# Semaphore-synchronised two-layer GNN kernel: ordering of the Pool engine's index staging across the three gather passes

A Trainium2 kernel in raw Bass, reviewed for correctness before it was run.

## The reference

~~~python
import numpy as np
import jax
import jax.numpy as jnp
def _softmax(x, axis=-1):
    return jax.nn.softmax(x, axis=axis)
def _gelu(x):
    return jax.nn.gelu(x, approximate=True)
def _silu(x):
    return jax.nn.silu(x)
def _sigmoid(x):
    return jax.nn.sigmoid(x)
def _layernorm(x, axis=-1, eps=1e-05):
    m = jnp.mean(x, axis=axis, keepdims=True)
    v = jnp.var(x, axis=axis, keepdims=True)
    return (x - m) / jnp.sqrt(v + eps)
def _scatter_add(tgt, idx, src, axis=0):
    return tgt.at[idx].add(src)
def _segment_sum(src, seg, n):
    return jax.ops.segment_sum(src, seg, n)
kernel_name = 'mk_gnn_resnorm_d2_gnn_r8_f2ce4d'
def setup_inputs(seed: int=0):
    np.random.seed(seed)
    _w = jnp.asarray
    def _rec_inputs():
        import jax
        import jax.numpy as jnp
        _gk = jax.random.key(seed)
        x = -0.0006008 + 1.001 * jax.random.normal(jax.random.fold_in(_gk, 1), (12500, 128), jnp.float32)
        src = jax.random.randint(jax.random.fold_in(_gk, 2), (200000,), 0, 12500, jnp.int32)
        dst = jnp.minimum((12500 * jax.random.uniform(jax.random.fold_in(_gk, 3), (200000,)) ** 2.0).astype(jnp.int32), 99999)
        _o = jnp.argsort(dst, stable=True)
        src = src[_o]
        dst = dst[_o]
        edge_type_16 = jax.random.randint(jax.random.fold_in(_gk, 12), (200000,), 0, 16, jnp.int32)
        return (x, src, dst, edge_type_16)
    x, src, dst, edge_type_16 = _rec_inputs()
    def _L0_gnn_setup():
        import jax, jax.numpy as jnp
        import numpy as np
        N_NODES = 2500
        N_EDGES = 80000
        HID = 128
        N_LAYERS = 2
        NEG_SLOPE = 0.1
        def _leaky(v):
            return jnp.where(v >= 0, v, NEG_SLOPE * v)
        key = jax.random.key(seed)
        ks = jax.random.split(key, 8)
        s = 1.0 / np.sqrt(HID)
        x = jax.random.normal(ks[0], (N_NODES, HID), dtype=jnp.float32)
        enc_w = jax.random.uniform(ks[1], (HID, HID), minval=-s, maxval=s, dtype=jnp.float32)
        enc_b = jax.random.uniform(ks[2], (HID,), minval=-s, maxval=s, dtype=jnp.float32)
        lin_l_w = jax.random.uniform(ks[3], (N_LAYERS, HID, HID), minval=-s, maxval=s, dtype=jnp.float32)
        lin_l_b = jax.random.uniform(ks[4], (N_LAYERS, HID), minval=-s, maxval=s, dtype=jnp.float32)
        lin_r_w = jax.random.uniform(ks[5], (N_LAYERS, HID, HID), minval=-s, maxval=s, dtype=jnp.float32)
        edge_index = jax.random.randint(ks[6], (2, N_EDGES), 0, N_NODES, dtype=jnp.int64)
        return {'x': x, 'enc_w': enc_w, 'enc_b': enc_b, 'lin_l_w': lin_l_w, 'lin_l_b': lin_l_b, 'lin_r_w': lin_r_w, 'edge_index': edge_index}
    _L0_gnn_all = _L0_gnn_setup()
    _L0_gnn_in = {k: v for k, v in _L0_gnn_all.items() if k in ('enc_w', 'enc_b', 'lin_l_w', 'lin_l_b', 'lin_r_w')}
    del _L0_gnn_all
    def _L1_gnn_setup():
        import jax, jax.numpy as jnp
        import numpy as np
        NUM_NODES = 12500
        NUM_EDGES = 80000
        IN_DIM = 128
        OUT_DIM = 128
        NUM_REL = 16
        key = jax.random.key(seed)
        k1, k2, k3, k4, k5 = jax.random.split(key, 5)
        x = jax.random.normal(k1, (NUM_NODES, IN_DIM), dtype=jnp.float32)
        edge_index = jax.random.randint(k2, (2, NUM_EDGES), 0, NUM_NODES, dtype=jnp.int64)
        edge_types = jax.random.randint(k3, (NUM_EDGES,), 0, NUM_REL, dtype=jnp.int64)
        rw_bound = float(np.sqrt(6.0 / (IN_DIM * OUT_DIM + NUM_REL)))
        relation_weights = jax.random.uniform(k4, (NUM_REL, IN_DIM, OUT_DIM), dtype=jnp.float32, minval=-rw_bound, maxval=rw_bound)
        sw_bound = float(np.sqrt(6.0 / (IN_DIM + OUT_DIM)))
        self_weight = jax.random.uniform(k5, (IN_DIM, OUT_DIM), dtype=jnp.float32, minval=-sw_bound, maxval=sw_bound)
        bias = jnp.zeros((OUT_DIM,), dtype=jnp.float32)
        return {'x': x, 'edge_index': edge_index, 'edge_types': edge_types, 'relation_weights': relation_weights, 'self_weight': self_weight, 'bias': bias}
    _L1_gnn_all = _L1_gnn_setup()
    _L1_gnn_in = {k: v for k, v in _L1_gnn_all.items() if k in ('relation_weights', 'self_weight', 'bias')}
    del _L1_gnn_all
    return {'x': x, 'src': src, 'dst': dst, 'edge_type_16': edge_type_16, 'L0_gnn_enc_w': _L0_gnn_in['enc_w'], 'L0_gnn_enc_b': _L0_gnn_in['enc_b'], 'L0_gnn_lin_l_w': _L0_gnn_in['lin_l_w'], 'L0_gnn_lin_l_b': _L0_gnn_in['lin_l_b'], 'L0_gnn_lin_r_w': _L0_gnn_in['lin_r_w'], 'L1_gnn_relation_weights': _L1_gnn_in['relation_weights'], 'L1_gnn_self_weight': _L1_gnn_in['self_weight'], 'L1_gnn_bias': _L1_gnn_in['bias']}
def reference(x, src, dst, edge_type_16, L0_gnn_enc_w, L0_gnn_enc_b, L0_gnn_lin_l_w, L0_gnn_lin_l_b, L0_gnn_lin_r_w, L1_gnn_relation_weights, L1_gnn_self_weight, L1_gnn_bias):
    import jax
    import jax.numpy as jnp
    def _L0_gnn_ref(x, enc_w, enc_b, lin_l_w, lin_l_b, lin_r_w, edge_index):
        import jax, jax.numpy as jnp
        import numpy as np
        N_NODES = 2500
        N_EDGES = 80000
        HID = 128
        N_LAYERS = 2
        NEG_SLOPE = 0.1
        def _leaky(v):
            return jnp.where(v >= 0, v, NEG_SLOPE * v)
        src, dst = (edge_index[0], edge_index[1])
        n = x.shape[0]
        deg = jax.ops.segment_sum(jnp.ones((src.shape[0],), x.dtype), dst, num_segments=n)
        inv_deg = (1.0 / jnp.maximum(deg, 1.0))[:, None]
        h = _leaky(x @ enc_w + enc_b)
        for l in range(N_LAYERS):
            msg = h[src]
            agg = jax.ops.segment_sum(msg, dst, num_segments=n) * inv_deg
            h = _leaky(agg @ lin_l_w[l] + lin_l_b[l] + h @ lin_r_w[l])
        return h
    def _L1_gnn_ref(x, edge_index, edge_types, relation_weights, self_weight, bias):
        import jax, jax.numpy as jnp
        import numpy as np
        NUM_NODES = 12500
        NUM_EDGES = 80000
        IN_DIM = 128
        OUT_DIM = 128
        NUM_REL = 16
        num_nodes = x.shape[0]
        self_msg = x @ self_weight
        transformed = jnp.einsum('ni,rio->rno', x, relation_weights)
        src = edge_index[0]
        dst = edge_index[1]
        msgs = transformed[edge_types, src]
        neighbor_msg = jax.ops.segment_sum(msgs, dst, num_segments=num_nodes)
        return jax.nn.relu(self_msg + neighbor_msg + bias)
    edge_index = jnp.stack([src, dst])
    x = _layernorm(x + _L0_gnn_ref(x, L0_gnn_enc_w, L0_gnn_enc_b, L0_gnn_lin_l_w, L0_gnn_lin_l_b, L0_gnn_lin_r_w, edge_index), axis=-1)
    x = _layernorm(x + _L1_gnn_ref(x, edge_index, edge_type_16, L1_gnn_relation_weights, L1_gnn_self_weight, L1_gnn_bias), axis=-1)
    return x
_drawn_inputs = setup_inputs
def setup_inputs(seed=0):
    import zlib
    import numpy as np
    out = dict(_drawn_inputs(seed))
    spreads = {'L1_gnn_bias': (0.0, 0.1)}
    factors = {'L0_gnn_enc_b': 5.78}
    for name, (base, spread) in spreads.items():
        noise = np.random.default_rng([zlib.crc32(name.encode()), seed]).standard_normal(out[name].shape)
        drawn = base * np.exp(spread * noise) if base else spread * noise
        out[name] = jnp.asarray(drawn.astype(out[name].dtype))
    for name, factor in factors.items():
        out[name] = (out[name] * factor).astype(out[name].dtype)
    return out
~~~

## The kernel before

This version failed with a data race:

~~~text
RaceCondition: Single-core race (core 0)
WRITE(idx_stage0) without proper synchronization with prior op WRITE(idx_stage0) which is Pool instruction #1675, but this WRITE is only synchronized with Pool instructions through #1658.
Prior Instruction I-377 :  PL TensorCopy out=[dt.int32@idx_stage0_set:[[16, 128], [1, 16]]] in=[dt.int32@row_idx_set:R[Pool_tmp_382][[1664, 128], [1, 16]]]  update:S[idx_staged0]++1
Current Instruction I-405 :  PL TensorCopy wait:S[table_ready1]>=784 out=[dt.int32@idx_stage0_set:[[16, 128], [1, 16]]] in=[dt.int32@row_idx_set:[[1664, 128], [1, 16]]]  update:S[idx_staged1]++1
~~~

~~~python
from contextlib import ExitStack
import concourse.bass as bass
from concourse import mybir
def kernel_body(nc, x, src, dst, etype, enc_w, enc_b, lin_l_w, lin_l_b, lin_r_w, rel_w, self_w, bias, out):
    F32 = mybir.dt.float32
    I32 = mybir.dt.int32
    ALU = mybir.AluOpType
    ACT = mybir.ActivationFunctionType
    X_AXIS = mybir.AxisListType.X
    ds = bass.ds
    P = 128
    N, D = x.shape
    E = src.shape[0]
    R = rel_w.shape[0]
    EPS = 1e-5
    SLOPE = 0.1
    CI = 2
    CH = CI * P
    NCH = -(-N // CH)
    NPAD = NCH * CH
    LAST = N - (NCH - 1) * CH
    W = 128
    MAX_WINDOWS = NPAD // W
    G = 4
    SLOTS = 4
    BT = G * SLOTS
    NB = 2 * -(-E // (2 * BT * P))
    EC = -(-(NB + 1) * BT // P)
    NG = EC * P // G
    GC = P // G
    FULL_C = E // (P * P)
    REM_T = (E - FULL_C * P * P) // P
    REM_E = E % P
    PAD_DST = 65536.0
    TB = 512 // D
    NT = R // TB
    assert D == P and E >= P and NPAD < 32768 and NT == 4 and N > CH and LAST > P
    h_table = [nc.dram_tensor(f"h_table{l}", (NPAD, D), F32).ap() for l in range(2)]
    rel_table = nc.dram_tensor("rel_table", (NPAD * R, D), F32).ap()
    t_idx_dram = nc.dram_tensor("t_idx_dram", (P, EC * P), I32).ap()
    group_range = nc.dram_tensor("group_range", (2, NG), F32).ap()
    h_rows_v = [t.rearrange("(c i p) f -> c p i f", i=CI, p=P) for t in h_table]
    rel_rows_v = rel_table.rearrange("(c i p r) f -> c i p (r f)", i=CI, p=P, r=R)
    x_v = x[0:(NCH - 1) * CH, :].rearrange("(c i p) f -> c p i f", i=CI, p=P)
    out_v = out[0:(NCH - 1) * CH, :].rearrange("(c i p) f -> c p i f", i=CI, p=P)
    TAIL = (NCH - 1) * CH
    ctx = ExitStack()
    with ctx:
        def sb(name, shape, dt=F32):
            return ctx.enter_context(nc.sbuf_tensor(name, shape, dt))
        def pb(name, shape):
            return ctx.enter_context(nc.psum_tensor(name, shape, F32))
        def sem(name):
            return ctx.enter_context(nc.semaphore(name))
        agg = sb("agg", [P, NPAD])
        hT = sb("hT", [P, NPAD])
        deg = sb("deg", [P, NPAD])
        rel_dst = sb("rel_dst", [P, EC * P])
        row_idx = sb("row_idx", [P, EC * P], I32)
        idx_stage = [sb(f"idx_stage{i}", [P, BT], I32) for i in range(2)]
        rows_in = [sb(f"rows_in{s}", [P, G, D]) for s in range(SLOTS)]
        onehot = [sb(f"onehot{i}", [P, G, W]) for i in range(2)]
        win_off = sb("win_off", [P, MAX_WINDOWS])
        base_row = sb("base_row", [1, NG], I32)
        nwin_i = sb("nwin_i", [P, 1], I32)
        done_row = sb("done_row", [1, P + 1], I32)
        x_in = sb("x_in", [P, CI, D])
        xT = sb("xT", [P, CH])
        aggn = xT
        hb = sb("hb", [P, CH])
        hs = sb("hs", [P, CH])
        y = hb[:].rearrange("p (i f) -> p i f", i=CI)
        yn = sb("yn", [P, CI, D])
        bn = sb("bn", [P, CI, 6])
        mv = sb("mv", [P, CI, 2])
        rstd = sb("rstd", [P, CI])
        std = sb("std", [P, CI])
        t_rows = sb("t_rows", [P, CI, R * D])
        h_rows = t_rows[:, 0, 0:CI * D].rearrange("p (i f) -> p i f", i=CI)
        w_enc = t_rows[:, 1, 0:D]
        o_rows = yn
        w_l = sb("w_l", [P, 2, D])
        w_r = sb("w_r", [P, 2, D])
        w_rel = sb("w_rel", [P, R * D])
        w_self = sb("w_self", [P, D])
        b_enc = sb("b_enc", [P, 1])
        b_l = sb("b_l", [P, 2])
        bias_bc = sb("bias_bc", [P, D])
        ident = sb("ident", [P, P])
        one = sb("one", [P, 1])
        zero = sb("zero", [P, 1])
        iota_i = rows_in[0][:, 0, :].bitcast(I32)
        win_i = rows_in[0][:, 1, 0:MAX_WINDOWS].bitcast(I32)
        bat_i = rows_in[0][:, 2, 0:NG // SLOTS].bitcast(I32)
        ET = EC * P
        ints, src_i, typ_i = (deg[:, k * ET:(k + 1) * ET].bitcast(I32) for k in range(3))
        dst_f, src_f, typ_f, masked = (agg[:, k * ET:(k + 1) * ET] for k in range(4))
        tile_range = rows_in[2][:, 0, 0:2 * EC].rearrange("p (j c) -> p j c", j=2)
        grp_range = rows_in[2][0:EC, 1, 0:2 * GC].rearrange("p (j g) -> p j g", j=2)
        range_bc = agg[:, 4 * ET:4 * ET + 2 * NG].rearrange("p (j g) -> p j g", j=2)
        base_f = agg[:, 4 * ET + 2 * NG:4 * ET + 3 * NG]
        assert NPAD >= 5 * ET + 3 * NG
        small = sb("small", [P, 4])
        bat_pen = rows_in[1][:, 0, 0:NG // SLOTS]
        bat_min = rows_in[1][:, 1, 0:NG // SLOTS]
        done_f = rows_in[1][0:1, 2, :]
        t_idx = agg[:, 4 * ET + 3 * NG:5 * ET + 3 * NG].bitcast(I32)
        ps_sum = [pb(f"ps_sum{i}", [P, 2, W]) for i in range(2)]
        ps_iota = pb("ps_iota", [P, W])
        ps_h = pb("ps_h", [P, CH])
        ps_rows = pb("ps_rows", [P, CI, D])
        ps_x = pb("ps_x", [P, CH])
        ps_t = [pb(f"ps_t{i}", [P, 512]) for i in range(2)]
        weights_in = sem("weights_in")
        edges_padded = sem("edges_padded")
        src_in, dst_in, typ_in = sem("src_in"), sem("dst_in"), sem("typ_in")
        consts_made = sem("consts_made")
        ident_zeroed = sem("ident_zeroed")
        setup_chain = sem("setup_chain")
        ranges_ready = sem("ranges_ready")
        ranges_turned = sem("ranges_turned")
        groups_ready = sem("groups_ready")
        groups_out = sem("groups_out")
        groups_in = sem("groups_in")
        lists_ready = sem("lists_ready")
        list_turned = sem("list_turned")
        list_taken = sem("list_taken")
        t_idx_out, t_idx_in = sem("t_idx_out"), sem("t_idx_in")
        batmin_ready = sem("batmin_ready")
        batmin_turned = sem("batmin_turned")
        steering_ready = sem("steering_ready")
        table_ready = [sem(f"table_ready{p}") for p in range(3)]
        idx_staged = [sem(f"idx_staged{p}") for p in range(3)]
        gathered = [[sem(f"gathered{p}_{s}") for s in range(SLOTS)] for p in range(3)]
        onehot_ready = [sem(f"onehot_ready{p}") for p in range(3)]
        group_summed = [sem(f"group_summed{p}") for p in range(3)]
        agg_updated = [sem(f"agg_updated{p}") for p in range(3)]
        deg_updated = sem("deg_updated")
        x_loaded = {n: sem(f"x_loaded{n}") for n in (0, 2)}
        x_turned = sem("x_turned")
        xT_ready = {n: sem(f"xT_ready{n}") for n in (0, 2)}
        aggn_ready = {n: sem(f"aggn_ready{n}") for n in (1, 2, 3)}
        h_summed = {n: sem(f"h_summed{n}") for n in (0, 1, 2)}
        h_biased = {n: sem(f"h_biased{n}") for n in (0, 1, 2)}
        h_ready = {n: sem(f"h_ready{n}") for n in (0, 1, 2)}
        rows_turned = {n: sem(f"rows_turned{n}") for n in (0, 1, 2, 3)}
        rows_ready = {n: sem(f"rows_ready{n}") for n in (0, 1, 3)}
        hT_ready = {n: sem(f"hT_ready{n}") for n in (0, 1)}
        node_chain = {n: sem(f"node_chain{n}") for n in (1, 2, 3)}
        y_ready = sem("y_ready")
        var_ready = {n: sem(f"var_ready{n}") for n in (2, 3)}
        std_ready = {n: sem(f"std_ready{n}") for n in (2, 3)}
        yn_ready = sem("yn_ready")
        yn_turned = sem("yn_turned")
        x1_kept = sem("x1_kept")
        block_summed = sem("block_summed")
        blocks_act = sem("blocks_act")
        blocks_dve = sem("blocks_dve")
        t_rows_free = [sem(f"t_rows_free{i}") for i in range(CI)]
        out_stored = sem("out_stored")
        held = sem("held")
        table = [h_table[0], h_table[1], rel_table]
        def held_wait(eng, signal, value):
            eng.wait_ge(signal, value)
            eng.sem_inc(held, 1)
        block = ctx.enter_context(nc.Block())
        @block.sync
        def _(sp):
            sp.wait_ge(edges_padded, 1)
            for vec, buf, arrived in ((dst, ints, dst_in), (src, src_i, src_in), (etype, typ_i, typ_in)):
                v = buf.rearrange("p (c e) -> p c e", e=P)
                if FULL_C:
                    sp.dma_start(v[:, 0:FULL_C, :], vec[0:FULL_C * P * P].rearrange("(c p e) -> p c e", p=P, e=P)
                                 ).then_inc(arrived, 16)
                if REM_T:
                    sp.dma_start(v[0:REM_T, FULL_C, :], vec[FULL_C * P * P:(E // P) * P].rearrange("(p e) -> p e", e=P)
                                 ).then_inc(arrived, 16)
                if REM_E:
                    sp.dma_start(v[REM_T:REM_T + 1, FULL_C, 0:REM_E],
                                 vec[(E // P) * P:E].rearrange("(p e) -> p e", p=1)).then_inc(arrived, 16)
            sp.dma_start(x_in[:], x_v[0]).then_inc(x_loaded[0], 16)
            def enc_load(c):
                held_wait(sp, x_turned, c)
                sp.dma_start(x_in[:], x_v[c]).then_inc(x_loaded[0], 16)
            def store_h(n, c):
                held_wait(sp, rows_ready[n], c + 1)
                sp.dma_start(h_rows_v[n][c], h_rows[:]).then_inc(table_ready[n], 16)
            sp.wait_ge(groups_ready, 1)
            sp.dma_start(group_range.rearrange("j (c g) -> c j g", g=GC), grp_range).then_inc(groups_out, 16)
            sp.wait_ge(groups_out, 16)
            sp.dma_start(range_bc[:], group_range.partition_broadcast(P)).then_inc(groups_in, 16)
            sp.wait_ge(list_taken, 3 * EC)
            sp.dma_start(t_idx_dram, t_idx[:]).then_inc(t_idx_out, 16)
            with sp.Fori(1, NCH - 1) as c:
                enc_load(c)
                store_h(0, c - 1)
            sp.wait_ge(x_turned, NCH - 1)
            sp.dma_start(x_in[:, 0, :], x[TAIL:TAIL + P, :]).then_inc(x_loaded[0], 16)
            sp.dma_start(x_in[0:LAST - P, 1, :], x[TAIL + P:N, :]).then_inc(x_loaded[0], 16)
            store_h(0, NCH - 2)
            store_h(0, NCH - 1)
            with sp.Fori(0, NCH) as c:
                store_h(1, c)
            sp.dma_start(x_in[:], x_v[0]).then_inc(x_loaded[2], 16)
            def store_table(c):
                for i in range(CI):
                    held_wait(sp, blocks_act, 4 * c + 2 * i + 2)
                    held_wait(sp, blocks_dve, 6 * c + 3 * i + 2)
                    sp.dma_start(rel_rows_v[c][i], t_rows[:, i, :]).then_inc(t_rows_free[i], 16)
            with sp.Fori(0, NCH - 2) as c:
                held_wait(sp, y_ready, c + 1)
                sp.dma_start(x_in[:], x_v[c + 1]).then_inc(x_loaded[2], 16)
                store_table(c)
            sp.wait_ge(y_ready, NCH - 1)
            sp.dma_start(x_in[:, 0, :], x[TAIL:TAIL + P, :]).then_inc(x_loaded[2], 16)
            sp.dma_start(x_in[0:LAST - P, 1, :], x[TAIL + P:N, :]).then_inc(x_loaded[2], 16)
            store_table(NCH - 2)
            store_table(NCH - 1)
            with sp.Fori(0, NCH - 1) as c:
                held_wait(sp, rows_ready[3], c + 1)
                sp.dma_start(out_v[c], o_rows[:]).then_inc(out_stored, 16)
            sp.wait_ge(rows_ready[3], NCH)
            sp.dma_start(out[TAIL:TAIL + P, :], o_rows[:, 0, :]).then_inc(out_stored, 16)
            sp.dma_start(out[TAIL + P:N, :], o_rows[0:LAST - P, 1, :]).then_inc(out_stored, 16)
            sp.wait_ge(out_stored, 16 * (NCH + 2))
        @block.gpsimd
        def _(pool):
            nc.gpsimd.memset(ident[:], 0.0).then_inc(ident_zeroed, 1)
            pool.wait_ge(ident_zeroed, 1)
            nc.gpsimd.affine_select(out=ident[:], in_=ident[:], compare_op=ALU.not_equal, fill=1.0, base=0,
                                    pattern=[[-1, P]], channel_multiplier=1).then_inc(consts_made, 1)
            nc.gpsimd.iota(iota_i[:], [[1, W]], base=0, channel_multiplier=0).then_inc(consts_made, 1)
            nc.gpsimd.iota(win_i[:], [[-W, MAX_WINDOWS]], base=0, channel_multiplier=0).then_inc(consts_made, 1)
            nc.gpsimd.iota(bat_i[:], [[1, NG // SLOTS]], base=0, channel_multiplier=-1).then_inc(consts_made, 1)
            nc.gpsimd.memset(one[:], 1.0).then_inc(consts_made, 1)
            nc.gpsimd.memset(zero[:], 0.0).then_inc(consts_made, 1)
            pool.wait_ge(steering_ready, 1)
            n_windows = pool.value_load(nwin_i[0:1, 0:1], min_val=1, max_val=MAX_WINDOWS)
            def stage(p, b, half):
                nc.gpsimd.tensor_copy(idx_stage[half][:], row_idx[:, ds(b * BT, BT)]).then_inc(idx_staged[p], 1)
            def batch(p, b, half):
                held_wait(pool, idx_staged[p], b + 1)
                for s in range(SLOTS):
                    held_wait(pool, group_summed[p], b * n_windows * SLOTS + s + 1)
                    if s == SLOTS - 1:
                        stage(p, b + 1, 1 - half)
                    for j in range(G):
                        t = s * G + j
                        nc.gpsimd.indirect_dma_start(
                            out=rows_in[s][:, j, :], out_offset=None, in_=table[p],
                            in_offset=bass.IndirectOffsetOnAxis(ap=idx_stage[half][:, t:t + 1], axis=0)
                            ).then_inc(gathered[p][s], 16)
            for p in range(3):
                if p > 0:
                    held_wait(pool, group_summed[p - 1], n_windows * (NB * SLOTS) + SLOTS)
                if p < 2:
                    pool.wait_ge(table_ready[p], 16 * NCH)
                else:
                    pool.dma_start(row_idx[:], t_idx_dram).then_inc(t_idx_in, 16)
                    pool.wait_ge(t_idx_in, 16)
                    for i in range(CI):
                        pool.wait_ge(t_rows_free[i], 16 * (NCH + 1))
                stage(p, 0, 0)
                with pool.Fori(0, NB // 2) as b2:
                    batch(p, b2 * 2, 0)
                    batch(p, b2 * 2 + 1, 1)
        @block.scalar
        def _(act):
            for t, a in ((w_enc, enc_w), (w_self, self_w)):
                act.dma_start(t[:], a).then_inc(weights_in, 16)
            act.dma_start(w_l[:], lin_l_w.rearrange("l i o -> i l o")).then_inc(weights_in, 16)
            act.dma_start(w_r[:], lin_r_w.rearrange("l i o -> i l o")).then_inc(weights_in, 16)
            act.dma_start(w_rel[:].rearrange("p (r o) -> p r o", o=D), rel_w.rearrange("r i o -> i r o")).then_inc(weights_in, 16)
            act.dma_start(b_enc[:], enc_b.rearrange("(p o) -> p o", o=1)).then_inc(weights_in, 16)
            for l in range(2):
                act.dma_start(b_l[:, l:l + 1], lin_l_b[l].rearrange("(p o) -> p o", o=1)).then_inc(weights_in, 16)
            act.dma_start(bias_bc[:], bias.partition_broadcast(P)).then_inc(weights_in, 16)
            act.wait_ge(weights_in, 16 * 9)
            def add_bias(n, c, b):
                act.wait_ge(h_summed[n], c + 1)
                nc.scalar.activation(hb[:], ps_h[:], ACT.Identity, bias=b).then_inc(h_biased[n], 1)
            def keep(n, c, first=False):
                act.wait_ge(h_ready[n], c + 1)
                nc.scalar.copy(hT[:, ds(c * CH, CH)], hs[:]).then_inc(hT_ready[n], 1)
                act.wait_ge(rows_turned[n], c + 1)
                if not first:
                    act.wait_ge(table_ready[n], 16 * c)
                nc.scalar.copy(h_rows[:], ps_rows[:]).then_inc(rows_ready[n], 1)
            def encode(c, first=False):
                act.wait_ge(x_turned, c + 1)
                nc.scalar.copy(xT[:], ps_x[:]).then_inc(xT_ready[0], 1)
                add_bias(0, c, b_enc[:, 0:1])
                keep(0, c, first)
            encode(0, True)
            with act.Fori(1, NCH) as c:
                encode(c)
            act.wait_ge(table_ready[0], 16 * NCH)
            def layer0(c, first=False):
                add_bias(1, c, b_l[:, 0:1])
                keep(1, c, first)
            layer0(0, True)
            with act.Fori(1, NCH) as c:
                layer0(c)
            def root(n, c):
                act.wait_ge(var_ready[n], c + 1)
                nc.scalar.activation(std[:], rstd[:], ACT.Sqrt).then_inc(std_ready[n], 1)
            def layer1(c):
                add_bias(2, c, b_l[:, 1:2])
                root(2, c)
                act.wait_ge(yn_ready, c + 1)
                nc.scalar.copy(deg[:, ds(c * CH, CH)].rearrange("p (i f) -> p i f", i=CI), yn[:]).then_inc(x1_kept, 1)
                act.wait_ge(yn_turned, c + 1)
                nc.scalar.copy(xT[:], ps_x[:]).then_inc(xT_ready[2], 1)
                for i in range(CI):
                    act.wait_ge(t_rows_free[i], 16 * (c + 1))
                    for j in (0, 2):
                        act.wait_ge(block_summed, 10 * c + 5 * i + j + 1)
                        nc.scalar.copy(t_rows[:, i, j * 512:(j + 1) * 512], ps_t[j % 2][:]).then_inc(blocks_act, 1)
            act.wait_ge(table_ready[1], 16 * NCH)
            for i in range(CI):
                act.sem_inc(t_rows_free[i], 16)
            with act.Fori(0, NCH) as c:
                layer1(c)
            with act.Fori(0, NCH) as c:
                root(3, c)
        @block.vector
        def _(dve):
            links = [0]
            def link(ins):
                links[0] += 1
                ins.then_inc(setup_chain, 1)
                dve.wait_ge(setup_chain, links[0])
            nc.vector.memset(src_i[:], 0)
            nc.vector.memset(typ_i[:], 0)
            link(nc.vector.memset(ints[:], int(PAD_DST)))
            dve.sem_inc(edges_padded, 1)
            n_in = 16 * ((FULL_C > 0) + (REM_T > 0) + (REM_E > 0))
            dve.wait_ge(dst_in, n_in)
            link(nc.vector.tensor_copy(dst_f[:], ints[:]))
            dst_v = dst_f.rearrange("p (c e) -> p c e", e=P)
            link(nc.vector.scalar_tensor_tensor(out=masked, in0=dst_f[:], scalar=float(NPAD), in1=dst_f[:],
                                                op0=ALU.is_lt, op1=ALU.mult))
            link(nc.vector.tensor_reduce(tile_range[:, 0, :], dst_v, X_AXIS, ALU.min))
            link(nc.vector.tensor_reduce(tile_range[:, 1, :], masked.rearrange("p (c e) -> p c e", e=P), X_AXIS, ALU.max))
            dve.sem_inc(ranges_ready, 1)
            dve.wait_ge(ranges_turned, 2)
            for k, op in ((0, ALU.min), (1, ALU.max)):
                link(nc.vector.tensor_reduce(grp_range[:, k, :], ps_t[0][0:EC, k * P:(k + 1) * P].rearrange("c (g j) -> c g j", j=G),
                                             X_AXIS, op))
            dve.sem_inc(groups_ready, 1)
            dve.wait_ge(src_in, n_in)
            link(nc.vector.tensor_copy(src_f[:], src_i[:]))
            dve.wait_ge(typ_in, n_in)
            link(nc.vector.tensor_copy(typ_f[:], typ_i[:]))
            link(nc.vector.scalar_tensor_tensor(out=typ_f[:], in0=src_f[:], scalar=float(R), in1=typ_f[:],
                                                op0=ALU.mult, op1=ALU.add))
            dve.sem_inc(lists_ready, 1)
            dve.wait_ge(consts_made, 6)
            link(nc.vector.tensor_copy(ps_iota[:], iota_i[:]))
            link(nc.vector.tensor_copy(win_off[:], win_i[:]))
            dve.wait_ge(groups_in, 16)
            link(nc.vector.tensor_tensor(base_f[:], range_bc[:, 1, :], range_bc[:, 0, :], ALU.subtract))
            link(nc.vector.tensor_reduce(small[:, 0:1], base_f[:], X_AXIS, ALU.max))
            link(nc.vector.tensor_copy(nwin_i[:], small[:, 0:1]))
            link(nc.vector.tensor_scalar(nwin_i[:], nwin_i[:], 7, None, ALU.arith_shift_right))
            link(nc.vector.tensor_copy(small[:, 1:2], nwin_i[:]))
            link(nc.vector.tensor_scalar(small[:, 2:3], small[:, 1:2], 1.0, None, ALU.add))
            link(nc.vector.tensor_copy(nwin_i[:], small[:, 2:3]))
            link(nc.vector.tensor_scalar(small[:, 3:4], small[:, 2:3], float(-W), float(NPAD), ALU.mult, ALU.add))
            link(nc.vector.tensor_scalar(base_f[:], range_bc[:, 0, :], small[:, 3:4], None, ALU.min))
            link(nc.vector.tensor_copy(base_row[:], base_f[0:1, :]))
            link(nc.vector.tensor_reduce(bat_min[:], range_bc[:, 0, :].rearrange("p (b s) -> p b s", s=SLOTS), X_AXIS, ALU.min))
            link(nc.vector.tensor_copy(bat_pen[:], bat_i[:]))
            link(nc.vector.tensor_scalar(bat_pen[:], bat_pen[:], 0.0, PAD_DST, ALU.is_le, ALU.mult))
            link(nc.vector.tensor_tensor(bat_min[:], bat_min[:], bat_pen[:], ALU.add))
            link(nc.vector.tensor_reduce(small[:, 0:1], bat_min[:], X_AXIS, ALU.min))
            dve.sem_inc(batmin_ready, 1)
            dve.wait_ge(batmin_turned, 1)
            link(nc.vector.tensor_scalar(done_f[:], ps_x[0:1, 0:P], float(NPAD), None, ALU.min))
            nc.vector.memset(done_row[0:1, 0:1], 0)
            link(nc.vector.tensor_copy(done_row[0:1, 1:P + 1], done_f[:]))
            link(nc.vector.tensor_scalar(done_row[0:1, 1:P + 1], done_row[0:1, 1:P + 1], 8, None, ALU.arith_shift_right))
            for k in range(3 * EC):
                lst, ch = divmod(k, EC)
                cols = slice(ch * P, (ch + 1) * P)
                dve.wait_ge(list_turned, k + 1)
                turned = ps_t[k % 2][:, 0:P]
                if lst == 0:
                    base_v = base_f[:, ch * GC:(ch + 1) * GC].unsqueeze(2).to_broadcast([P, GC, G])
                    nc.vector.tensor_tensor(rel_dst[:, cols].rearrange("p (g j) -> p g j", j=G),
                                            turned.rearrange("p (g j) -> p g j", j=G), base_v,
                                            ALU.subtract).then_inc(list_taken, 1)
                else:
                    nc.vector.tensor_copy((row_idx, t_idx)[lst - 1][:, cols], turned).then_inc(list_taken, 1)
            dve.wait_ge(list_taken, 3 * EC)
            dve.wait_ge(t_idx_out, 16)
            nc.vector.memset(agg[:], 0.0)
            link(nc.vector.memset(deg[:], 0.0))
            dve.sem_inc(steering_ready, 1)
            n_windows = dve.value_load(nwin_i[0:1, 0:1], min_val=1, max_val=MAX_WINDOWS)
            def leaky(n, c):
                dve.wait_ge(h_biased[n], c + 1)
                nc.vector.scalar_tensor_tensor(out=hs[:], in0=hb[:], scalar=SLOPE, in1=hb[:],
                                               op0=ALU.mult, op1=ALU.max).then_inc(h_ready[n], 1)
            with dve.Fori(0, NCH) as c:
                leaky(0, c)
            def batch(p, b):
                bases = [dve.value_load(base_row[0:1, ds(b * SLOTS + s, 1)], min_val=0, max_val=NPAD - W)
                         for s in range(SLOTS)]
                with dve.Fori(0, n_windows) as w:
                    q = (b * n_windows + w) * SLOTS
                    def make_onehot(s):
                        dst_v = rel_dst[:, ds(b * BT + s * G, G)].unsqueeze(2).to_broadcast([P, G, W])
                        iota_v = ps_iota[:].unsqueeze(1).to_broadcast([P, G, W])
                        nc.vector.scalar_tensor_tensor(out=onehot[s % 2][:], in0=dst_v, scalar=win_off[:, ds(w, 1)], in1=iota_v,
                                                       op0=ALU.add, op1=ALU.is_equal).then_inc(onehot_ready[p], 1)
                    def add_window(s):
                        dve.wait_ge(group_summed[p], q + SLOTS + s + 1)
                        cols = ds((bases[s] + w * W).with_bounds(min_val=0, max_val=NPAD - W), W)
                        if p == 0:
                            dve.wait_ge(deg_updated, q + s + 1)
                            nc.vector.tensor_tensor(deg[:, cols], deg[:, cols], ps_sum[s % 2][:, 1, :],
                                                    ALU.add).then_inc(deg_updated, 1)
                        dve.wait_ge(agg_updated[p], q + s + 1)
                        nc.vector.tensor_tensor(agg[:, cols], agg[:, cols], ps_sum[s % 2][:, 0, :],
                                                ALU.add).then_inc(agg_updated[p], 1)
                    make_onehot(0)
                    for s in range(1, SLOTS):
                        make_onehot(s)
                        add_window(s - 1)
                    add_window(SLOTS - 1)
            def chain(n, c, per_chunk):
                at = [0]
                def link(ins):
                    at[0] += 1
                    ins.then_inc(node_chain[n], 1)
                    held_wait(dve, node_chain[n], c * per_chunk + at[0])
                return link
            def take_sums(n, c, b):
                cols = ds(c * CH, CH)
                dve.wait_ge(agg_updated[n - 1], (b + 1) * n_windows * SLOTS + 1)
                if n == 3:
                    nc.vector.tensor_copy(aggn[:], agg[:, cols]).then_inc(aggn_ready[n], 1)
                    return
                nc.vector.tensor_tensor(aggn[:], agg[:, cols], deg[:, cols], ALU.mult).then_inc(aggn_ready[n], 1)
                held_wait(dve, aggn_ready[n], c + 1)
            def norm(n, c, lk, to, done):
                for i in range(CI):
                    ins = nc.vector.bn_stats(bn[:, i, :], y[:, i, :])
                lk(ins)
                for i in range(CI):
                    ins = nc.vector.bn_aggr(mv[:, i, :], bn[:, i, :])
                lk(ins)
                nc.vector.tensor_scalar(rstd[:], mv[:, :, 1], EPS, None, ALU.add).then_inc(var_ready[n], 1)
                held_wait(dve, std_ready[n], c + 1)
                lk(nc.vector.reciprocal(rstd[:], std[:]))
                for i in range(CI):
                    ins = nc.vector.tensor_scalar(to[:, i, :], y[:, i, :], mv[:, i, 0:1], rstd[:, i:i + 1],
                                                  ALU.subtract, ALU.mult)
                ins.then_inc(done, 1)
            def node0(c, b):
                lk = chain(1, c, 3)
                cols = ds(c * CH, CH)
                dve.wait_ge(deg_updated, (b + 1) * n_windows * SLOTS + 1)
                lk(nc.vector.tensor_scalar(deg[:, cols], deg[:, cols], 1.0, None, ALU.max))
                lk(nc.vector.reciprocal(deg[:, cols], deg[:, cols]))
                take_sums(1, c, b)
                lk(nc.vector.tensor_copy(agg[:, cols], zero[:].to_broadcast([P, CH])))
                leaky(1, c)
            def node1(c, b):
                lk = chain(2, c, 5)
                cols = ds(c * CH, CH)
                take_sums(2, c, b)
                lk(nc.vector.tensor_copy(agg[:, cols], zero[:].to_broadcast([P, CH])))
                leaky(2, c)
                dve.wait_ge(rows_turned[2], c + 1)
                dve.wait_ge(x_loaded[2], 16 * (c + 1))
                ins = nc.vector.tensor_tensor(y[:], ps_rows[:], x_in[:], ALU.add)
                lk(ins)
                dve.sem_inc(y_ready, 1)
                norm(2, c, lk, yn, yn_ready)
                for i in range(CI):
                    for j in (1, 3):
                        dve.wait_ge(block_summed, 10 * c + 5 * i + j + 1)
                        if j == 1:
                            dve.wait_ge(t_rows_free[i], 16 * (c + 1))
                        nc.vector.tensor_copy(t_rows[:, i, j * 512:(j + 1) * 512], ps_t[j % 2][:]).then_inc(blocks_dve, 1)
                    dve.wait_ge(block_summed, 10 * c + 5 * i + 5)
                    nc.vector.tensor_tensor(hT[:, ds(c * CH + i * P, P)], ps_t[0][:, 0:D], bias_bc[:],
                                            ALU.add).then_inc(blocks_dve, 1)
            def node2(c, b):
                lk = chain(3, c, 5)
                cols = ds(c * CH, CH)
                take_sums(3, c, b)
                dve.wait_ge(rows_turned[3], c + 1)
                lk(nc.vector.tensor_tensor(y[:], ps_rows[:], hT[:, cols].rearrange("p (i f) -> p i f", i=CI), ALU.add))
                lk(nc.vector.scalar_tensor_tensor(out=y[:], in0=y[:], scalar=0.0,
                                                  in1=deg[:, cols].rearrange("p (i f) -> p i f", i=CI),
                                                  op0=ALU.max, op1=ALU.add))
                dve.wait_ge(out_stored, 16 * (c + 1))
                norm(3, c, lk, o_rows, rows_ready[3])
            dve.sem_inc(deg_updated, 1)
            for p, node in enumerate((node0, node1, node2)):
                if p == 1:
                    dve.wait_ge(weights_in, 16 * 9)
                if p == 2:
                    dve.sem_inc(out_stored, 16)
                    dve.wait_ge(x1_kept, NCH)
                    dve.wait_ge(blocks_dve, 6 * NCH)
                dve.sem_inc(agg_updated[p], 1)
                with dve.Fori(0, NB) as b:
                    batch(p, b)
                    lo = dve.value_load(done_row[0:1, ds(b, 1)], min_val=0, max_val=NCH)
                    hi = dve.value_load(done_row[0:1, ds(b + 1, 1)], min_val=0, max_val=NCH)
                    with dve.If(lo < hi):
                        with dve.Fori(lo, hi) as c:
                            node(c, b)
        @block.tensor
        def _(pe):
            pe.wait_ge(consts_made, 6)
            pe.wait_ge(ranges_ready, 1)
            for k in range(2):
                nc.tensor.transpose(ps_t[0][0:EC, k * P:(k + 1) * P], tile_range[:, k, :], ident[:]).then_inc(ranges_turned, 1)
            pe.wait_ge(batmin_ready, 1)
            nc.tensor.transpose(ps_x[0:1, 0:P], small[:, 0:1], ident[:]).then_inc(batmin_turned, 1)
            pe.wait_ge(lists_ready, 1)
            for k in range(3 * EC):
                lst, ch = divmod(k, EC)
                if k >= 2:
                    pe.wait_ge(list_taken, k - 1)
                nc.tensor.transpose(ps_t[k % 2][:, 0:P], (dst_f, src_f, typ_f)[lst][:, ch * P:(ch + 1) * P],
                                    ident[:]).then_inc(list_turned, 1)
            pe.wait_ge(weights_in, 16 * 9)
            pe.wait_ge(steering_ready, 1)
            n_windows = pe.value_load(nwin_i[0:1, 0:1], min_val=1, max_val=MAX_WINDOWS)
            def turn(to, frm, done):
                for i in range(CI):
                    ins = nc.tensor.transpose(to(i), frm(i), ident[:])
                ins.then_inc(done, 1)
            def turn_state(n, c):
                pe.wait_ge(h_ready[n], c + 1)
                turn(lambda i: ps_rows[:, i, :], lambda i: hs[:, i * P:(i + 1) * P], rows_turned[n])
            def encode(c, loads):
                pe.wait_ge(x_loaded[0], loads)
                turn(lambda i: ps_x[:, i * P:(i + 1) * P], lambda i: x_in[:, i, :], x_turned)
                pe.wait_ge(xT_ready[0], c + 1)
                nc.tensor.matmul(ps_h[:], w_enc[:], xT[:], start=True, stop=True).then_inc(h_summed[0], 1)
                if c is not None:
                    turn_state(0, c)
            with pe.Fori(0, NCH - 1) as c:
                encode(c, 16 * (c + 1))
            encode(NCH - 1, 16 * (NCH + 1))
            def batch(p, b):
                with pe.Fori(0, n_windows) as w:
                    q = (b * n_windows + w) * SLOTS
                    for s in range(SLOTS):
                        pe.wait_ge(gathered[p][s], 16 * G * (b + 1))
                        pe.wait_ge(onehot_ready[p], q + s + 1)
                        for j in range(G):
                            ins = nc.tensor.matmul(ps_sum[s % 2][:, 0, :], rows_in[s][:, j, :], onehot[s % 2][:, j, :],
                                                   start=(j == 0), stop=(j == G - 1))
                        if p == 0:
                            for j in range(G):
                                ins = nc.tensor.matmul(ps_sum[s % 2][:, 1, :], one[:].to_broadcast([P, P]), onehot[s % 2][:, j, :],
                                                       start=(j == 0), stop=(j == G - 1))
                        ins.then_inc(group_summed[p], 1)
            def dense(n, c):
                l = n - 1
                pe.wait_ge(hT_ready[l], c + 1)
                pe.wait_ge(aggn_ready[n], c + 1)
                nc.tensor.matmul(ps_h[:], w_l[:, l, :], aggn[:], start=True, stop=False)
                nc.tensor.matmul(ps_h[:], w_r[:, l, :], hT[:, ds(c * CH, CH)], start=False, stop=True).then_inc(h_summed[n], 1)
                turn_state(n, c)
            def node0(c):
                dense(1, c)
            def node1(c):
                dense(2, c)
                pe.wait_ge(yn_ready, c + 1)
                turn(lambda i: ps_x[:, i * P:(i + 1) * P], lambda i: yn[:, i, :], yn_turned)
                pe.wait_ge(xT_ready[2], c + 1)
                for i in range(CI):
                    lhsT = xT[:, i * P:(i + 1) * P]
                    for j in range(NT + 1):
                        if j == 0 and i == 1:
                            pe.wait_ge(blocks_dve, 6 * c + 3)
                        if j in (2, 4):
                            pe.wait_ge(blocks_act, 4 * c + 2 * i + j // 2)
                        if j == 3:
                            pe.wait_ge(blocks_dve, 6 * c + 3 * i + 1)
                        if j < NT:
                            nc.tensor.matmul(ps_t[j % 2][:], lhsT, w_rel[:, j * 512:(j + 1) * 512],
                                             start=True, stop=True).then_inc(block_summed, 1)
                        else:
                            nc.tensor.matmul(ps_t[0][:, 0:D], lhsT, w_self[:], start=True, stop=True).then_inc(block_summed, 1)
            def node2(c):
                pe.wait_ge(aggn_ready[3], c + 1)
                turn(lambda i: ps_rows[:, i, :], lambda i: aggn[:, i * P:(i + 1) * P], rows_turned[3])
            for p, node in enumerate((node0, node1, node2)):
                pe.sem_inc(group_summed[p], SLOTS)
                with pe.Fori(0, NB) as b:
                    batch(p, b)
                    lo = pe.value_load(done_row[0:1, ds(b, 1)], min_val=0, max_val=NCH)
                    hi = pe.value_load(done_row[0:1, ds(b + 1, 1)], min_val=0, max_val=NCH)
                    with pe.If(lo < hi):
                        with pe.Fori(lo, hi) as c:
                            node(c)
_INS = ['x', 'src', 'dst', 'edge_type_16', 'L0_gnn_enc_w', 'L0_gnn_enc_b', 'L0_gnn_lin_l_w', 'L0_gnn_lin_l_b',
        'L0_gnn_lin_r_w', 'L1_gnn_relation_weights', 'L1_gnn_self_weight', 'L1_gnn_bias']
def kernel(**inputs):
    import numpy as _np
    import concourse.bacc as _bacc
    from concourse import mybir as _mybir
    from concourse.bass_utils import run_bass_kernel_spmd as _run
    nc = _bacc.Bacc("TRN2", target_bir_lowering=False, num_devices=1)
    arrays, args = {}, []
    for name in _INS:
        a = _np.ascontiguousarray(inputs[name])
        arrays[f"in_{name}_dram"] = a
        args.append(nc.dram_tensor(f"in_{name}_dram", a.shape, _mybir.dt.from_np(a.dtype), kind="ExternalInput").ap())
    shape = inputs['x'].shape
    args.append(nc.dram_tensor("out_0_dram", shape, _mybir.dt.float32, kind="ExternalOutput").ap())
    kernel_body(nc, *args)
    r = _run(nc, [arrays], core_ids=[0])
    return r.results[0]["out_0_dram"]
~~~

## The change

The kernel runs two GraphSAGE layers and one relational layer as three gather-and-sum passes over dst-sorted edges, with per-chunk dense work, residuals and layernorms between them. Pool copies each batch's row indices into one of two staging buffers and issues indirect DMAs from it. The change makes Pool wait, before a new pass, until every staging copy of the previous pass has completed. That orders the new pass's first copy after the spare last copy, and orders the `row_idx` reload after the last read of `row_idx`.

~~~diff
--- before.py
+++ after.py
@@ -252,8 +252,9 @@
                             ).then_inc(gathered[p][s], 16)
             for p in range(3):
                 if p > 0:
                     held_wait(pool, group_summed[p - 1], n_windows * (NB * SLOTS) + SLOTS)
+                    pool.wait_ge(idx_staged[p - 1], NB + 1)
                 if p < 2:
                     pool.wait_ge(table_ready[p], 16 * NCH)
                 else:
                     pool.dma_start(row_idx[:], t_idx_dram).then_inc(t_idx_in, 16)
~~~

## The check

The check is the build for the chip, then a run in the instruction-level simulator with its race detector on. The run must end, and the outputs must be finite and agree with the reference within bounds. The ways it can end:

A. it passes
B. a data race: two accesses to the same memory (SBUF, PSUM or DRAM) that nothing orders, a PSUM bank conflict among them
C. a semaphore race: a wait that different increments can meet, or an increment or clear that is not ordered with a wait and can change what the wait sees
D. deadlock or hang: instructions wait on each other for ever, whether the build finds the cycle, the simulator stops, or the run times out
E. NaN or inf turns up in an output or on the way
F. wrong values: finite, but they differ from the reference by more than the check allows
G. a read of memory that was never written or still holds another tile's data, or an access out of bounds
H. the build refuses the kernel: no space, an operand or instruction that the hardware rules do not allow, or a check of the builder such as low-precision accumulation
I. the chip stops the program with an error

## The review, before the run

Sizes: NCH = 49, NPAD = 12544, LAST = 212, NB = 98, EC = 13. Dst density is at least about 8 edges per node, so 512 edges span about 64 nodes and n_windows is 1.

**The changed wait.** `stage(p, 0, 0)` increments `idx_staged[p]` once and each of the 98 batches once more. The total is 99 = NB + 1, so the wait can be met and covers the spare copy into `idx_stage[0]`. Readers of that buffer are batch 96's gathers, closed by `gathered` and `group_summed`. At p = 2 the wait precedes `pool.dma_start(row_idx[:], t_idx_dram)`, so that write follows every staging read. The reported race is closed. The run now enters pass 1, so code from there on has to be checked afresh.

**Gather buffers, pass 1.** `rows_in` is free after the full `group_summed[0]` count. `onehot` and `ps_sum` alternate: each `onehot` reuse follows the `group_summed` wait in the matching `add_window`, and each `ps_sum` reuse follows the matching `add_window` through `onehot_ready`. Safe.

**xT/aggn.** DVE writes aggn, PE reads it, ACT overwrites it after `h_summed[2]`, and PE reads it as `lhsT`. DVE's next write follows `block_summed` at 10c+10. Safe.

**hb/y, hs, yn, deg.** ACT waits `yn_ready` before its next `add_bias`. ACT's read of yn precedes `xT_ready[2]`, which reaches DVE through PE. Safe.

**ps_t.** Reuses wait on `blocks_act` 4c+2i+1 and 4c+2i+2, and on `blocks_dve` 6c+3i+1 and 6c+3. Per chunk there are 4 ACT copies, 6 DVE operations and 10 matmuls, which match. The eight PSUM tensors can each have a bank. Safe.

**t_rows.** The initial 16 plus one store per chunk meets 16(c+1), and Pool's final 16·50 is reachable. Safe.

**Chains.** `chain(2, c, 5)` and `chain(3, c, 5)` each have exactly five links. Safe.

**x_in in pass 1: least trust.** SP loads `x_v[0]`, then `x_v[1]` to `x_v[47]` in `Fori(0, NCH - 2)`. That is 48 DMAs, so `x_loaded[2]` is 768. After `y_ready >= 48`, SP issues two tail DMAs back to back, `x_in[:, 0, :]` and `x_in[0:LAST - P, 1, :]`, each adding 16. The full count is 800.

The consumer in `node1` is `dve.wait_ge(x_loaded[2], 16 * (c + 1))`. At c = 48 it asks for 784, only one of the two tail loads. The next instruction reads all of `x_in[:]`. The encoder handles the same tail correctly with `encode(NCH - 1, 16 * (NCH + 1))`, which is 800; `node1` has no counterpart.

Nothing else closes this. `rows_turned[2]` comes from PE and says nothing about the SP loads. The `t_rows_free` wait in `node1` comes after the read. The Trainium skill's DMA page says completion is not FIFO per issuing engine and that two in-flight DMAs sharing a semaphore can fill each other's count. Either tail load, or a mixture of their increments, can therefore meet 784.

The loads are issued while DVE is still in chunk 47, so values would probably be correct in simulation. The ordering is still unproved. A detector that treats the two completions as unordered reports an ambiguous wait, before the read. One that treats the queue as FIFO reports an x_in data race instead. The kernel's own habit favours the first: `dst_in`, `src_in`, `typ_in` and `gathered[p][s]` are separate and waited on only at full totals.

**Other DMA counts.** `out_stored` ends at 16·51 = initial + 48 + 2, and is waited on at the total. `table_ready` stores are serialised by ACT's wait. `weights_in` is waited on at 144. Safe.

**Shapes, numerics, initialisation.** `src*16+type` is at most 199999, exact in fp32. Staging reads columns up to 1584 of 1664. Partitions 84–127 of the tail's second block hold old finite data. The sums and norms are fp32. No deadlock was found: each pass-1 and pass-2 wait is reachable.

Chances: A 8%, B 31%, C 52%, D 3%, E 1%, F 3%, G 1%, H 1%, I 0%.

Forecast: C

## The result

The version failed with a semaphore race.

~~~text
SemaphoreRace: DVE (I-1559) waits for semaphore $150 x_loaded2 >= 784, which can be met by SP (I-165) (incremented it to 784) and also by SP (I-166) (incremented it to 800): on hardware the wait may pass after either.
~~~

## The repair

A later version passed the same check. Against the failing version:

~~~diff
--- before.py
+++ after.py
@@ -137,6 +137,7 @@
         agg_updated = [sem(f"agg_updated{p}") for p in range(3)]
         deg_updated = sem("deg_updated")
         x_loaded = {n: sem(f"x_loaded{n}") for n in (0, 2)}
+        x_tail = {n: sem(f"x_tail{n}") for n in (0, 2)}
         x_turned = sem("x_turned")
         xT_ready = {n: sem(f"xT_ready{n}") for n in (0, 2)}
         aggn_ready = {n: sem(f"aggn_ready{n}") for n in (1, 2, 3)}
@@ -179,6 +180,10 @@
                     sp.dma_start(v[REM_T:REM_T + 1, FULL_C, 0:REM_E],
                                  vec[(E // P) * P:E].rearrange("(p e) -> p e", p=1)).then_inc(arrived, 16)
             sp.dma_start(x_in[:], x_v[0]).then_inc(x_loaded[0], 16)
+            def load_tail(n):
+                sp.dma_start(x_in[:, 0, :], x[TAIL:TAIL + P, :]).then_inc(x_tail[n], 16)
+                sp.wait_ge(x_tail[n], 16)
+                sp.dma_start(x_in[0:LAST - P, 1, :], x[TAIL + P:N, :]).then_inc(x_loaded[n], 16)
             def enc_load(c):
                 held_wait(sp, x_turned, c)
                 sp.dma_start(x_in[:], x_v[c]).then_inc(x_loaded[0], 16)
@@ -195,8 +200,7 @@
                 enc_load(c)
                 store_h(0, c - 1)
             sp.wait_ge(x_turned, NCH - 1)
-            sp.dma_start(x_in[:, 0, :], x[TAIL:TAIL + P, :]).then_inc(x_loaded[0], 16)
-            sp.dma_start(x_in[0:LAST - P, 1, :], x[TAIL + P:N, :]).then_inc(x_loaded[0], 16)
+            load_tail(0)
             store_h(0, NCH - 2)
             store_h(0, NCH - 1)
             with sp.Fori(0, NCH) as c:
@@ -212,8 +216,7 @@
                 sp.dma_start(x_in[:], x_v[c + 1]).then_inc(x_loaded[2], 16)
                 store_table(c)
             sp.wait_ge(y_ready, NCH - 1)
-            sp.dma_start(x_in[:, 0, :], x[TAIL:TAIL + P, :]).then_inc(x_loaded[2], 16)
-            sp.dma_start(x_in[0:LAST - P, 1, :], x[TAIL + P:N, :]).then_inc(x_loaded[2], 16)
+            load_tail(2)
             store_table(NCH - 2)
             store_table(NCH - 1)
             with sp.Fori(0, NCH - 1) as c:
@@ -550,7 +553,7 @@
                     turn_state(0, c)
             with pe.Fori(0, NCH - 1) as c:
                 encode(c, 16 * (c + 1))
-            encode(NCH - 1, 16 * (NCH + 1))
+            encode(NCH - 1, 16 * NCH)
             def batch(p, b):
                 with pe.Fori(0, n_windows) as w:
                     q = (b * n_windows + w) * SLOTS
~~~

## Which parts matter

Each of these was run through the same check:

- only the part of the repair at lines 140 to 140 (from `x_turned = sem("x_turned")`) of the failing version: failed with a semaphore race, as before
- only the part of the repair at lines 553 to 553 (from `encode(NCH - 1, 16 * (NCH + 1))`) of the failing version: failed with a semaphore race ("SemaphoreRace: PE (I-2010) waits for semaphore $149 x_loaded0 >= 784, which can be met by SP (I-93) (incremented it to 784) and also by SP (I-94) (incremented it to 800): on hardware the wait may pass after either.")
- the repair without its part at lines 198 to 199 (from `sp.dma_start(x_in[:, 0, :], x[TAIL:TAIL + P, :]).then_inc(x_loaded[0],`) of the failing version: failed with a semaphore race ("SemaphoreRace: PE (I-2011) waits for semaphore $149 x_loaded0 >= 784, which can be met by SP (I-93) (incremented it to 784) and also by SP (I-94) (incremented it to 800): on hardware the wait may pass after either.")
- the repair without its part at lines 215 to 216 (from `sp.dma_start(x_in[:, 0, :], x[TAIL:TAIL + P, :]).then_inc(x_loaded[2],`) of the failing version: failed with a semaphore race, as before
- the repair without its part at lines 553 to 553 (from `encode(NCH - 1, 16 * (NCH + 1))`) of the failing version: deadlocked ("DeadlockException: Deadlock detected! / simulate(): machine quiescent with 21 timeline(s) still parked — deadlock: /   core 0 I-100: parked on SemWait { wait: SyncWait { sync_type: semaphore, id: 172, ant_name: Some("rows_ready0"), wait_mode: sem_ge_imm, wait_value: Some(49), wait_reg: None }, receive_overhead_ns: 0 }")

## Why

**The fault.** SP loads `x_in` for layer 1 through one semaphore, `x_loaded[2]`. It issues `x_v[0]`, then one load per trip of `sp.Fori(0, NCH - 2)`. With NCH = 49 that is 1 + 47 = 48 loads, so the count stands at 768. After `sp.wait_ge(y_ready, NCH - 1)` SP issues the two tail loads with no wait between them:

`sp.dma_start(x_in[:, 0, :], x[TAIL:TAIL + P, :]).then_inc(x_loaded[2], 16)`
`sp.dma_start(x_in[0:LAST - P, 1, :], x[TAIL + P:N, :]).then_inc(x_loaded[2], 16)`

These take it to 784 and 800. DVE's `node1` runs `dve.wait_ge(x_loaded[2], 16 * (c + 1))`. At c = 48 that asks for 784 and then reads all of `x_in[:]`. Two transfers were needed, but the wait counts one.

The message gives the same numbers: the wait on `x_loaded2 >= 784` can be met by I-165, counted to 784, or by I-166, counted to 800. Nothing orders the two completions, so 784 does not say which half has landed.

Earlier trips are not exposed. The load for chunk c + 1 is held by `held_wait(sp, y_ready, c + 1)`, so DVE has already passed its wait for chunk c, and only one increment is outstanding.

The added `idx_staged` wait has no part in this. The earlier run stopped at Pool's staging copy for pass 1, before DVE could reach chunk 48 of that pass. The tail count is identical in both versions.

**What removes it.** `load_tail(2)` replaces the pair, using the new `x_tail` semaphore. The first half increments `x_tail[2]`, SP waits for its full 16, and only then issues the second half, which alone takes `x_loaded[2]` from 768 to 784. DVE's unchanged wait can then be met by one transfer only, and that transfer was issued after the first half had landed. This is a cure: 784 now really means both halves. The run without the part at lines 215 to 216 fails as before, so this repair needs that replacement. Declaring `x_tail` alone changes nothing.

**The encoder lines.** These did not cause the reported failure. The encoder waited for the full total, `encode(NCH - 1, 16 * (NCH + 1))`, which is 800, and the failing run raised nothing there. The repair moves the encoder to the same scheme, and its two edits must go together:

- With the new wait of `16 * NCH` but the old pair of loads, PE's wait for 784 on `x_loaded0` becomes the same ambiguous wait. Two runs show it.
- With `load_tail(0)` but the old wait for 800, the run deadlocks. In SP's order, the last `x_loaded[0]` increment, to 784, belongs to `load_tail(0)`; `store_h(0, NCH - 1)` follows and parks on `rows_ready0` at 49. By the code, the 49th increment comes from ACT's last `keep`. ACT's `encode` first waits for `x_turned`, which PE gives only after its wait for 800. No further load comes.

**Not settled.** Keeping the encoder as it was and changing only layer 1 (`x_tail`, `load_tail` and the lines at 215 to 216) should also remove the ambiguous wait by the counts; not run. Making DVE wait for 800 on the last chunk alone was also not run. Whether any `x_in` value was actually stale in the failing run is not shown.

## On a chip

Yes, it could do harm: the Trainium skill's page "DMA: Bandwidth & Descriptors" says that two DMAs in flight on one semaphore can fill each other's count, and that completion is not FIFO per issuing engine, so DVE could add chunk 47's old rows into the residual of some of the last 212 nodes. By that page's rule the 84-partition second half uses 14 engines on HWDGE, so 2 of its 16 counts arrive at once without any data. The loads are issued well before the read, while chunk 47 is still being normalised, so a wrong result may be rare; no run on a chip is shown.

## The review in hindsight

The review found the fault and chose the right letter. The deciding step was to count the loads rather than the trips: 48 DMAs give 768, the tail adds 32, and "At c = 48 it asks for 784, only one of the two tail loads." Comparing that with the encoder's wait for 800 showed that the layer-1 consumer lacked the matching total. The review then looked for any other ordering, rejecting `rows_turned[2]` and the later `t_rows_free` wait.

The choice between a semaphore race and a data race rested on the kernel's habit elsewhere, and 31% stayed on B. The page it had already cited was the firmer ground: completions of two loads on one queue are unordered, so the wait itself is ambiguous before any read happens.

"The run now enters pass 1, so code from there on has to be checked afresh" was the useful frame: it sent the search past the one changed line into code that the earlier failure had hidden.

## What to carry to other kernels

When a loop's last trip is served by more DMAs than the others, recompute the semaphore total for that trip and check that every consumer waits for it. Two DMAs in flight on one semaphore make any wait above the count before them and below their joint total ambiguous: wait for the total of every DMA then in flight on it, or give the first its own semaphore and wait on it before issuing the second. When the number of increments changes, change the consumer's wait with it; the partial repairs show a semaphore race one way and a deadlock the other. After a change that clears a first failure, check the code that the earlier run never reached.
